# Reordering of the expert hidden layer and routing steps in the last token groups, with the freed score banks used for hidden activations

A Trainium2 kernel in Tile, reviewed for correctness before it was run.

## The reference

~~~python
import numpy as np
import jax
import jax.numpy as jnp
def _softmax(x, axis=-1):
    return jax.nn.softmax(x, axis=axis)
def _gelu(x):
    return jax.nn.gelu(x, approximate=True)
def _silu(x):
    return jax.nn.silu(x)
def _sigmoid(x):
    return jax.nn.sigmoid(x)
def _layernorm(x, axis=-1, eps=1e-05):
    m = jnp.mean(x, axis=axis, keepdims=True)
    v = jnp.var(x, axis=axis, keepdims=True)
    return (x - m) / jnp.sqrt(v + eps)
def _scatter_add(tgt, idx, src, axis=0):
    return tgt.at[idx].add(src)
def _segment_sum(src, seg, n):
    return jax.ops.segment_sum(src, seg, n)
kernel_name = 'mk_adaln_d1_jaxref_r4_191584'
def setup_inputs(seed: int=0):
    np.random.seed(seed)
    _w = jnp.asarray
    def _L0_attn_setup():
        import jax, jax.numpy as jnp
        import numpy as np
        D_MODEL = 256
        N_HEADS = 16
        D_HEAD = D_MODEL // N_HEADS
        EPS = 1e-06
        def _phi(x):
            return jax.nn.elu(x) + 1.0
        key = jax.random.key(seed)
        k1, k2, k3 = jax.random.split(key, 3)
        x = jax.random.normal(k1, (4, 1024, D_MODEL), dtype=jnp.float32)
        s = 1.0 / np.sqrt(D_MODEL)
        w_qkv = jax.random.uniform(k2, (3 * D_MODEL, D_MODEL), minval=-s, maxval=s, dtype=jnp.float32)
        w_out = jax.random.uniform(k3, (D_MODEL, D_MODEL), minval=-s, maxval=s, dtype=jnp.float32)
        return {'x': x, 'w_qkv': w_qkv, 'w_out': w_out}
    _L0_attn_in = _L0_attn_setup()
    def _L0_ffn_setup():
        import math
        import jax, jax.numpy as jnp
        import numpy as np
        D_MODEL = 256
        D_HIDDEN = 512
        N_EXPERTS = 8
        TOP_K = 2
        CAPACITY_FACTOR = 1.25
        def _moe_forward(x, w_router, w_gate, w_down):
            B, T, D = x.shape
            N = B * T
            xf = x.reshape(N, D)
            logits = xf.astype(jnp.float32) @ w_router.T
            gates = jax.nn.softmax(logits, axis=-1)
            topk_gates, topk_idx = jax.lax.top_k(gates, TOP_K)
            expert_mask = jax.nn.one_hot(topk_idx, N_EXPERTS, dtype=jnp.int32).sum(axis=1)
            capacity = math.ceil(N / N_EXPERTS * CAPACITY_FACTOR)
            position_in_expert = jnp.cumsum(expert_mask, axis=0) - 1
            expert_mask = expert_mask * (position_in_expert < capacity)
            keep = jnp.take_along_axis(expert_mask, topk_idx, axis=1) > 0
            topk_gates = topk_gates * keep
            topk_gates = topk_gates / (topk_gates.sum(axis=-1, keepdims=True) + 1e-06)
            hidden = jax.nn.silu(xf @ w_gate.T)
            combine = (topk_gates[:, :, None] * jax.nn.one_hot(topk_idx, N_EXPERTS, dtype=topk_gates.dtype)).sum(axis=1)
            y = jnp.zeros((N, D), dtype=x.dtype)
            for e in range(N_EXPERTS):
                y = y + combine[:, e:e + 1] * (hidden @ w_down[e].T)
            return y.reshape(B, T, D)
        key = jax.random.key(seed)
        k0, k1, k2, k3 = jax.random.split(key, 4)
        B, T = (2, 512)
        x = jax.random.normal(k0, (B, T, D_MODEL), dtype=jnp.float32)
        w_router = jax.random.normal(k1, (N_EXPERTS, D_MODEL), dtype=jnp.float32) * 0.02
        w_gate = jax.random.normal(k2, (D_HIDDEN, D_MODEL), dtype=jnp.float32) * 0.02
        w_down = jax.random.normal(k3, (N_EXPERTS, D_MODEL, D_HIDDEN), dtype=jnp.float32) * 0.02
        return {'x': x, 'w_router': w_router, 'w_gate': w_gate, 'w_down': w_down}
    _L0_ffn_in = _L0_ffn_setup()
    _L0_c = _w((lambda *s: np.random.randn(*s).astype(np.float32) * 0.05)(4, 256))
    _L0_wmod = _w((lambda *s: np.random.randn(*s).astype(np.float32) * 0.05)(256, 6 * 256) * 256 ** (-0.5))
    _d = {'L0_attn_x': _L0_attn_in['x'], 'L0_attn_w_qkv': _L0_attn_in['w_qkv'], 'L0_attn_w_out': _L0_attn_in['w_out'], 'L0_ffn_w_router': _L0_ffn_in['w_router'], 'L0_ffn_w_gate': _L0_ffn_in['w_gate'], 'L0_ffn_w_down': _L0_ffn_in['w_down'], 'L0_c': _L0_c, 'L0_wmod': _L0_wmod}
    _x0 = _d['L0_attn_x']
    _d['L0_attn_x'] = jax.random.normal(jax.random.fold_in(jax.random.key(seed), 1), (4, 2048, 256), dtype=_x0.dtype)
    del _x0
    return _d
def reference(L0_attn_x, L0_attn_w_qkv, L0_attn_w_out, L0_ffn_w_router, L0_ffn_w_gate, L0_ffn_w_down, L0_c, L0_wmod):
    def _L0_attn_ref(x, w_qkv, w_out):
        import jax, jax.numpy as jnp
        import numpy as np
        D_MODEL = 256
        N_HEADS = 16
        D_HEAD = D_MODEL // N_HEADS
        EPS = 1e-06
        def _phi(x):
            return jax.nn.elu(x) + 1.0
        B, L, D = x.shape
        H, dh = (N_HEADS, D_HEAD)
        qkv = jnp.einsum('bld,ed->ble', x, w_qkv)
        qkv = qkv.reshape(B, L, 3, H, dh).transpose(2, 0, 3, 1, 4)
        q, k, v = (_phi(qkv[0]), _phi(qkv[1]), qkv[2])
        qT = q.transpose(2, 0, 1, 3)
        kT = k.transpose(2, 0, 1, 3)
        vT = v.transpose(2, 0, 1, 3)
        S0 = jnp.zeros((B, H, dh, dh), dtype=x.dtype)
        z0 = jnp.zeros((B, H, dh), dtype=x.dtype)
        def step(carry, inp):
            S, z = carry
            q_t, k_t, v_t = inp
            S = S + k_t[..., :, None] * v_t[..., None, :]
            z = z + k_t
            num = jnp.einsum('bhde,bhd->bhe', S, q_t)
            den = jnp.maximum(jnp.sum(z * q_t, axis=-1, keepdims=True), EPS)
            return ((S, z), num / den)
        _, out = jax.lax.scan(step, (S0, z0), (qT, kT, vT))
        out = out.transpose(1, 0, 2, 3).reshape(B, L, D)
        return jnp.einsum('bld,ed->ble', out, w_out)
    def _L0_ffn_ref(x, w_router, w_gate, w_down):
        import math
        import jax, jax.numpy as jnp
        import numpy as np
        D_MODEL = 256
        D_HIDDEN = 512
        N_EXPERTS = 8
        TOP_K = 2
        CAPACITY_FACTOR = 1.25
        def _moe_forward(x, w_router, w_gate, w_down):
            B, T, D = x.shape
            N = B * T
            xf = x.reshape(N, D)
            logits = xf.astype(jnp.float32) @ w_router.T
            gates = jax.nn.softmax(logits, axis=-1)
            topk_gates, topk_idx = jax.lax.top_k(gates, TOP_K)
            expert_mask = jax.nn.one_hot(topk_idx, N_EXPERTS, dtype=jnp.int32).sum(axis=1)
            capacity = math.ceil(N / N_EXPERTS * CAPACITY_FACTOR)
            position_in_expert = jnp.cumsum(expert_mask, axis=0) - 1
            expert_mask = expert_mask * (position_in_expert < capacity)
            keep = jnp.take_along_axis(expert_mask, topk_idx, axis=1) > 0
            topk_gates = topk_gates * keep
            topk_gates = topk_gates / (topk_gates.sum(axis=-1, keepdims=True) + 1e-06)
            hidden = jax.nn.silu(xf @ w_gate.T)
            combine = (topk_gates[:, :, None] * jax.nn.one_hot(topk_idx, N_EXPERTS, dtype=topk_gates.dtype)).sum(axis=1)
            y = jnp.zeros((N, D), dtype=x.dtype)
            for e in range(N_EXPERTS):
                y = y + combine[:, e:e + 1] * (hidden @ w_down[e].T)
            return y.reshape(B, T, D)
        return _moe_forward(x, w_router, w_gate, w_down)
    x = L0_attn_x
    mod = (_silu(L0_c) @ L0_wmod).reshape(L0_c.shape[0], 6, 1, -1)
    sa, ca, ga, sb, cb, gb = (mod[:, 0], mod[:, 1], mod[:, 2], mod[:, 3], mod[:, 4], mod[:, 5])
    ga = (2 * (ga >= 0) - 1) * jnp.maximum(jnp.abs(ga), 0.25)
    gb = (2 * (gb >= 0) - 1) * jnp.maximum(jnp.abs(gb), 0.25)
    h = _layernorm(x, axis=-1) * (1 + ca) + sa
    x = x + ga * _L0_attn_ref(h, L0_attn_w_qkv, L0_attn_w_out)
    h = _layernorm(x, axis=-1) * (1 + cb) + sb
    x = x + gb * _L0_ffn_ref(h, L0_ffn_w_router, L0_ffn_w_gate, L0_ffn_w_down)
    return x
_drawn_inputs = setup_inputs
def setup_inputs(seed=0):
    import zlib
    import numpy as np
    out = dict(_drawn_inputs(seed))
    spreads = {}
    factors = {'L0_attn_w_qkv': 8.0,
     'L0_attn_w_out': 8.0,
     'L0_ffn_w_router': 5.86,
     'L0_ffn_w_gate': 5.214,
     'L0_ffn_w_down': 5.135,
     'L0_c': 4.64,
     'L0_wmod': 4.574}
    for name, (base, spread) in spreads.items():
        noise = np.random.default_rng([zlib.crc32(name.encode()), seed]).standard_normal(out[name].shape)
        drawn = base * np.exp(spread * noise) if base else spread * noise
        out[name] = jnp.asarray(drawn.astype(out[name].dtype))
    for name, factor in factors.items():
        out[name] = (out[name] * factor).astype(out[name].dtype)
    return out
~~~

## The kernel before

This version passed the check below.

Parts that the change does not touch are left out, as marked.

~~~python
import math
from contextlib import ExitStack
import concourse.bass as bass
import concourse.tile as tile
from concourse import mybir
from concourse.masks import make_identity, make_upper_triangular
from concourse._compat import with_exitstack
F32 = mybir.dt.float32
AF = mybir.ActivationFunctionType
ALU = mybir.AluOpType
AX = mybir.AxisListType
P = 128
NB, L, D = 4, 2048, 256
DH = 16
NE = 8
HID = 512
N = NB * L
CAP = math.ceil(N / NE * 1.25)
G = 512
NT = G // P
GPB = L // G
NH = D // P
HPH = P // DH
NF = HID // P
LN_EPS = 1e-5
DEN_EPS = 1e-6
GATE_EPS = 1e-6
I32 = mybir.dt.int32
SLOTS = NE * CAP
O_SMALL = D + NH * 32
O_CW, O_TOK, O_NB, W = HID, HID + NE, HID + NE + 4, HID + NE + 4 + NB
FAR = 65536.0
HB = 3
TPE = CAP // P
BLOCKS = [(0, TPE % 4)] * (TPE % 4 > 0) + [(i, 4) for i in range(TPE % 4, TPE, 4)]
@with_exitstack
def adaln_block(ctx: ExitStack, tc, x, wqkvT, woutT, wrT, wgT, wdT, cT, wmod, out):
    nc = tc.nc
    PSUM = bass.MemoryType.PSUM
    const = ctx.enter_context(tc.tile_pool(name="const", bufs=1))
    ps = ctx.enter_context(tc.tile_pool(name="ps", bufs=3, space=PSUM))
    tokens = ctx.enter_context(ExitStack())
    xpool = tokens.enter_context(tc.tile_pool(name="xpool", bufs=5))
    def bank(name):
        return ps.tile([P, 512], F32, tag="bank", name=name)
# ... lines 46 to 48 left out
    def load_x(g):
        xs[g] = xpool.tile([P, NT, D], F32, tag="x", name=f"x_{g}")
        nc.sync.dma_start(xs[g], xg[g])
    ident = const.tile([P, P], F32, name="ident")
    tri = const.tile([P, P], F32, name="tri")
    bd = const.tile([P, 2, DH], F32, name="bd")
    mod32 = const.tile([P, 32], F32, name="mod32")
    ones = const.tile([P, P], F32, name="ones")
    ones_g = const.tile([P, G], F32, name="ones_g")
    hsel = const.tile([P, HPH], F32, name="hsel")
    par = const.tile([P, 2], F32, name="par")
    tri8 = const.tile([P, NE, NE], F32, name="tri8")
    hpick = const.tile([P, NH, 32], F32, name="hpick")
    spread = const.tile([P, NH * HPH, DH], F32, name="spread")
    mhalf = const.tile([P, 2 * NT], F32, name="mhalf")
    vpads = [const.tile([P, NT, D // 32, 3, DH], F32, name=f"vpad{i}") for i in range(2)]
    slots = tc.dram_tile([SLOTS, W], F32, name="slots")
    mod_d = tc.dram_tile([NB, 2, D], F32, name="mod_d")
    free = const.tile([P, W], F32, name="free")
    tok0 = const.tile([P, NT], F32, name="tok0")
    cnt0 = const.tile([P, NE], F32, name="cnt0")
    last_slot = const.tile([P, NE], F32, name="last_slot")
    choice = const.tile([P, 2], F32, name="choice")
    wqkv_sb = const.tile([P, NH, 3 * D], F32, name="wqkv_sb")
    wout_sb = const.tile([P, NH, D], F32, name="wout_sb")
    wr_sb = const.tile([P, NH, NE], F32, name="wr_sb")
    wg_sb = const.tile([P, NH, HID], F32, name="wg_sb")
    wr32 = const.tile([P, NH, 32], F32, name="wr32")
    modc = const.tile([P, 4, NH, NB], F32, name="modc")
    modr = const.tile([P, NB, 2, D], F32, name="modr")
    ps_sc = tokens.enter_context(tc.tile_pool(name="ps_sc", bufs=1, space=PSUM))
    ps_o = tokens.enter_context(tc.tile_pool(name="ps_o", bufs=1, space=PSUM))
    w1 = tokens.enter_context(tc.tile_pool(name="w1", bufs=1))
    w2 = tokens.enter_context(tc.tile_pool(name="w2", bufs=2))
    w4 = tokens.enter_context(tc.tile_pool(name="w4", bufs=4))
    small = tokens.enter_context(tc.tile_pool(name="small", bufs=2))
    setup = ExitStack()
    sp = setup.enter_context(tc.tile_pool(name="setup", bufs=1))
# ... lines 87 to 133 left out
    c_sb = sp.tile([P, NH, NB], F32, name="c_sb")
    wmod_sb = sp.tile([P, NH, 6 * D], F32, name="wmod_sb")
    sc = sp.tile([P, NH, NB], F32, name="sc")
# ... lines 137 to 148 left out
    def silu_c():
        th = sp.tile([P, NH, NB], F32, name="th_c")
# ... lines 151 to 153 left out
    def modulation_columns(which, at):
        pc = bank(f"pc_{at}")
        for i, m in enumerate(which):
            for h in range(NH):
# ... lines 158 to 171 left out
    mod_rows = sp.tile([NB, 2, D], F32, name="mod_rows")
    def row_products(i, pair):
        pg = bank(f"pg_{i}")
        for n, m in enumerate(pair):
            for k in range(NH):
# ... lines 177 to 181 left out
    def gate_rows(pg):
        sgn = sp.tile([NB, 2 * D], F32, name="sgn")
        neg = sp.tile([NB, 2 * D], F32, name="neg")
# ... lines 185 to 194 left out
    def token_rows():
        setup.close()
        hpool = tokens.enter_context(tc.tile_pool(name="hpool", bufs=1))
        for i in range(HB):
            hr = hpool.tile([P, NT, W], F32, name=f"hrow{i}")
            nc.gpsimd.memset(hr[:, :, O_TOK:], 0.0)
            hrows.append(hr)
    def after(later, earlier):
        for e in earlier:
            tc.add_manual_dep(
# ... lines 205 to 211 left out
    G_ = {}
    def sums(g):
        xn = G_["xna", g] = w1.tile([P, NT, D], F32, tag="xna", name=f"xna_{g}")
        sm = small.tile([P, NT], F32, tag="suma", name=f"suma_{g}")
        for j in range(NT):
            nc.scalar.activation(xn[:, j, :], xs[g][:, j, :], AF.Identity, accum_out=sm[:, j : j + 1])
        nm = G_["nm"] = small.tile([P, 2 * NT], F32, tag="nm", name=f"nm_{g}")
        nc.gpsimd.tensor_scalar(nm[:, NT:], sm, -1.0 / D, None, ALU.mult)
    def second_moments(g):
        nm = G_.setdefault("nm", None)
        if nm is None:
            nm = G_["nm"] = small.tile([P, 2 * NT], F32, tag="nm", name=f"nm2_{g}")
        mv = small.tile([P, NT, 2], F32, tag="mvm", name=f"mvm_{g}")
        for j in range(NT):
            nc.vector.bn_aggr(mv[:, j, :], G_["stm"][:, j, :])
        ve = G_["ve"] = small.tile([P, 2 * NT], F32, tag="ve", name=f"ve_{g}")
        nc.gpsimd.tensor_scalar(ve[:, :NT], mv[:, :, 1], LN_EPS, None, ALU.add)
        nc.gpsimd.tensor_scalar(nm[:, :NT], mv[:, :, 0], -1.0, None, ALU.mult)
    def squares(a):
        xn, nm = G_["xna", a], G_["nm"]
        sq = G_["sq", a] = small.tile([P, NT], F32, tag="sqa", name=f"sqa_{a}")
# ... lines 233 to 237 left out
    def deviations(m, a):
        if a is not None and ("sq", a) not in G_:
            squares(a)
        nm = G_.pop("nm")
        ve = G_.pop("ve", None)
        lo, hi = 0 if m is not None else NT, 2 * NT if a is not None else NT
        if ve is None:
            ve = small.tile([P, 2 * NT], F32, tag="ve", name=f"vea_{a}")
        if a is not None:
            nc.gpsimd.tensor_scalar(ve[:, NT:], G_.pop(("sq", a)), 1.0 / D, LN_EPS, ALU.mult, ALU.add)
        rstd = small.tile([P, 2 * NT], F32, tag="rstd", name=f"rstd_{m}_{a}")
        nc.gpsimd.tensor_tensor(rstd[:, lo:hi], ve[:, lo:hi], mhalf[:, lo:hi], ALU.pow)
        nmr = small.tile([P, 2 * NT], F32, tag="nmr", name=f"nmr_{m}_{a}")
# ... lines 251 to 253 left out
    def stats(g, j, src):
        if j == 0:
            G_["stm"] = small.tile([P, NT, 6], F32, tag="stm", name=f"stm_{g}")
        nc.vector.bn_stats(G_["stm"][:, j, :], src[:, j, :])
    def spread_of(part, which="m"):
        g, j0, n = part
        st = G_["stm"]
        mv = small.tile([P, NT, 2], F32, tag="mvm", name=f"mvm_{g}_{j0}")
        for j in range(n):
            nc.vector.bn_aggr(mv[:, j, :], st[:, j0 + j, :])
        ve = small.tile([P, NT], F32, tag="vem", name=f"vem_{g}_{j0}")
        nc.gpsimd.tensor_scalar(ve[:, :n], mv[:, :n, 1], LN_EPS, None, ALU.add)
        rstd = small.tile([P, NT], F32, tag="rstdm", name=f"rstdm_{g}_{j0}")
        nc.gpsimd.tensor_tensor(rstd[:, :n], ve[:, :n], mhalf[:, :n], ALU.pow)
        nm = small.tile([P, NT], F32, tag="nmm", name=f"nmm_{g}_{j0}")
        nc.gpsimd.tensor_scalar(nm[:, :n], mv[:, :n, 0], -1.0, None, ALU.mult)
        nmr = small.tile([P, NT], F32, tag="nmrm", name=f"nmrm_{g}_{j0}")
        nc.gpsimd.tensor_tensor(nmr[:, :n], nm[:, :n], rstd[:, :n], ALU.mult)
        G_["ns", which] = nmr, rstd
    def normalise(part, which, src, dst):
        g, j0, n = part
        nmr, rstd = G_.pop(("ns", which))
        for j in range(n):
            nc.scalar.activation(
                dst[:, j0 + j, :], src[:, j0 + j, :], AF.Identity, bias=nmr[:, j : j + 1], scale=rstd[:, j : j + 1]
            )
    def to_features(part, which, m):
        g, j0, n = part
        b = g // GPB
        xn = G_.pop(("xna", g)) if which == "a" else G_["xnm", g]
        hT = w1.tile([P, NH, G], F32, tag=f"hT{which}", name=f"hT{which}_{g}_{j0}", bufs=1 if which == "a" else 2)
        for h in range(NH):
            pt = bank(f"pt{which}_{g}_{h}_{j0}")
            for j in range(n):
                nc.tensor.transpose(pt[:, j * P : (j + 1) * P], xn[:, j0 + j, h * P : (h + 1) * P], ident)
# ... lines 289 to 291 left out
            )
        G_[f"hT{which}", g if which == "a" else part] = hT
    def project(g, name, h, o, bufs, later=False):
        if h == 0:
            G_[name, g] = w2.tile([P, NH, G], F32, tag=name, name=f"{name}_{g}", bufs=bufs)
        hT, dst = G_["hTa", g], G_[name, g]
        pq = bank(f"p{name}_{g}_{h}")
        for k in range(NH):
            nc.tensor.matmul(
                pq, wqkv_sb[:, k, o + h * P : o + (h + 1) * P], hT[:, k, :], start=(k == 0), stop=(k == NH - 1)
            )
        ex = w2.tile([P, G], F32, tag="ex", name=f"ex{name}_{g}_{h}")
# ... lines 304 to 309 left out
    def finish_keys(g):
        for h in range(NH):
            kT, ex = G_["k", g], G_.pop(("ex", g, h))
            nc.vector.scalar_tensor_tensor(kT[:, h, :], ex, 1.0, kT[:, h, :], ALU.min, ALU.add)
    def values(g, j):
        hT, vp = G_["hTa", g], vpads[g % 2]
        pv = bank(f"pv_{g}_{j}")
        for i in range(2):
            for k in range(NH):
# ... lines 319 to 330 left out
    def keys_by_token(g):
        kT = G_["k", g]
        kk = G_["kk", g] = w2.tile([P, NT, NH, P], F32, tag="kk", name=f"kk_{g}")
        for j in range(0, NT, 2):
            pk = bank(f"pk_{g}_{j}")
            for i in range(2):
                for h in range(NH):
# ... lines 338 to 344 left out
    def running_keys(g, hs):
        kT = G_["k", g]
        if 0 in hs:
            G_["zc", g] = w2.tile([P, NH, G], F32, tag="zc", name=f"zc_{g}")
            G_["qs", g] = w2.tile([P, NH, G], F32, tag="qs", name=f"qs_{g}")
        zc = G_["zc", g]
        for h in hs:
            nc.vector.tensor_tensor_scan(
                zc[:, h, :], ones_g, kT[:, h, :],
                0.0 if g % GPB == 0 else G_["zc", g - 1][:, h, G - 1 : G],
                ALU.mult, ALU.add,
            )
            nc.gpsimd.tensor_tensor(G_["qs", g][:, h, :], zc[:, h, :], G_["q", g][:, h, :], ALU.mult)
    def denominators(g):
        zq = G_["qs", g]
        pd = bank(f"pd_{g}")[:, :P]
        for h in range(NH):
            for j in range(NT):
# ... lines 363 to 366 left out
        den = small.tile([P, P], F32, tag="den", name=f"den_{g}")
        nc.vector.tensor_scalar(den, pd, DEN_EPS, None, ALU.max)
        rden = small.tile([P, P], F32, tag="rden", name=f"rden_{g}")
# ... lines 370 to 372 left out
    def scaled_q(g):
        rden, qT = G_.pop(("rden", g)), G_.pop(("q", g))
        qs = G_["qs", g]
        pr = ps_sc.tile([P, 4, NH, 2, P], F32, tag="psc", name=f"pr_{g}")
# ... lines 377 to 389 left out
    def heads_apart(g, hs=tuple(range(NH))):
        qs = G_["qs", g]
        if 0 in hs:
            G_["qeo", g] = w2.tile([P, NH, 2, G], F32, tag="qeo", name=f"qeo_{g}")
# ... lines 394 to 397 left out
    def scores(g, j):
        kT, qeo = G_["k", g], G_["qeo", g]
        cols = slice(j * P, (j + 1) * P)
        psc = ps_sc.tile([P, 4, NH, 2, P], F32, tag="psc", name=f"psc_{g}_{j}")
        for h in range(NH):
            for a in range(4):
                r = 32 * a
                nc.tensor.matmul(
                    psc[:, a, h], kT[r : r + 32, h, cols], qeo[r : r + 32, h, :, cols],
                    start=True, stop=True,
                )
        for m in range(2):
            at = w4.tile([P, 2 * NH * 2, P], F32, tag="at", name=f"at_{g}_{j}_{m}")
            masked = nc.vector.tensor_tensor(
                at,
                psc[:, 2 * m : 2 * m + 2].rearrange("p i h q t -> p (i h q) t"),
                tri.unsqueeze(1).to_broadcast([P, 2 * NH * 2, P]),
                ALU.mult,
# ... lines 416 to 426 left out
                )
    def take_out(last, g, j):
        lo = 0 if last is not None else D
        hi = D + 32 * NH if g is not None else D
        both = w2.tile([P, D + 32 * NH], F32, tag="both", name=f"both_{g}_{j}")
        nc.scalar.copy(both[:, lo:hi], G_["po"][:, lo:hi])
        if last is not None:
            G_[("oT",) + last] = both[:, :D].rearrange("p (h t) -> p h t", h=NH)
        if g is None:
            return
        add = both[:, D:]
        if g % GPB == 0 and j == 0:
            G_["s_acc"] = add
        elif g % GPB == 0 and j == 1:
            s_acc = w1.tile([P, NH * 32], F32, tag="s_acc", name=f"s_acc_{g}")
            nc.gpsimd.tensor_tensor(s_acc, G_["s_acc"], add, ALU.add)
            G_["s_acc"] = s_acc
        else:
            nc.gpsimd.tensor_tensor(G_["s_acc"], G_["s_acc"], add, ALU.add)
        s_msk = w2.tile([P, NH, 2, DH], F32, tag="s_msk", name=f"s_msk_{g}_{j}")
        nc.gpsimd.tensor_tensor(
            s_msk, G_["s_acc"].rearrange("p (h q e) -> p h q e", h=NH, q=2),
            bd.unsqueeze(1).to_broadcast([P, NH, 2, DH]), ALU.mult,
        )
        G_["s_new"] = s_msk
    def out_bank(name):
        G_["po"] = ps_o.tile([P, 512], F32, tag="po", name=name)
    def from_state(g, j):
        out_bank(f"po_{g}_{j}")
        po = G_["po"]
        if g % GPB == 0 and j == 0:
            return
        for h in range(NH):
            for a in range(4):
                r = slice(32 * a, 32 * a + 32)
                nc.tensor.matmul(
                    po[r, h * P : (h + 1) * P], G_["s_old"][r, h].rearrange("p q e -> p (q e)"),
                    G_["qs", g][r, h, j * P : (j + 1) * P],
                    start=(h == 0), stop=False,
                )
    def attend(g, j):
        po, vp = G_["po"], vpads[g % 2]
        att = [G_.pop(("at", g, j, m)) for m in range(2)]
        first = g % GPB == 0 and j == 0
        for h in range(NH):
            for q in range(2):
                for a in range(4):
                    nc.tensor.matmul(
                        po[32 * a : 32 * a + 32, h * P : (h + 1) * P],
                        vp[:, j, h * 4 + a, q : q + 2, :],
                        att[a // 2][:, a % 2, h, q, :],
                        start=(first and q == 0),
                        stop=(q == 1 and (first or h == NH - 1)),
                    )
    def gated_out(b):
        wob = G_["wob", b] = w2.tile([P, NH, D], F32, tag="wob", name=f"wob_{b}")
        for h in range(NH):
            nc.gpsimd.tensor_tensor(wob[:, h, :], wout_sb[:, h, :], modr[:, b, 0, :], ALU.mult)
    def project_out(g, j):
        wob, oT, xt = G_["wob", g // GPB], G_.pop(("oT", g, j)), xs[g]
        pw = bank(f"pw_{g}_{j}")
        for h in range(NH):
            nc.tensor.matmul(pw[:, :D], oT[:, h, :], wob[:, h, :], start=(h == 0), stop=(h == NH - 1))
        nc.vector.tensor_tensor(xt[:, j, :], xt[:, j, :], pw[:, :D], ALU.add)
        stats(g, j, xt)
    to_slots, added = [], [[] for _ in range(NE + 1)]
    def second_norm(part):
        g, j0, n = part
        b, hr = g // GPB, hrows[g % HB]
        if j0 == 0:
            if g % GPB < HB:
                nc.gpsimd.memset(hr[:, :, O_NB:], 0.0)
                nc.gpsimd.memset(hr[:, :, O_NB + b], 1.0)
            nc.gpsimd.tensor_scalar(hr[:, :, O_TOK], tok0, float(g * G), None, ALU.add)
            G_["xnm", g] = w1.tile([P, NT, D], F32, tag="xnm", name=f"xnm_{g}")
        normalise(part, "m", xs[g], G_["xnm", g])
    def hidden(part, *tiles):
        g, j0, n = part
        hT, hr = G_["hTm", part], hrows[g % HB]
        for j in tiles:
            ph = bank(f"ph_{g}_{j0 + j}")
            for k in range(NH):
                nc.tensor.matmul(
                    ph, hT[:, k, j * P : (j + 1) * P], wg_sb[:, k, :], start=(k == 0), stop=(k == NH - 1)
                )
            th = w1.tile([P, HID], F32, tag="th", name=f"th_{g}_{j0 + j}")
            nc.scalar.activation(th, ph, AF.Tanh, scale=0.5)
            nc.vector.scalar_tensor_tensor(hr[:, j0 + j, :HID], th, 1.0, ph, ALU.add, ALU.mult)
    def logits(part):
        g, j0, n = part
        hT = G_["hTm", part]
        pl = bank(f"pl_{g}_{j0}")
        for k in range(NH):
            for j in range(n):
                nc.tensor.matmul(
                    pl[32 * j : 32 * j + 32, :P], wr32[:, k, :], hT[:, k, j * P : (j + 1) * P],
                    start=(k == 0), stop=(k == NH - 1),
                )
        lgT = small.tile([P, P], F32, tag="lgT", name=f"lgT_{g}_{j0}")
        nc.scalar.copy(lgT[: 32 * n, :], pl[: 32 * n, :P])
        G_["lgT", part] = lgT
    state = {}
    def logits_by_token(part, beside=False):
        g, j0, n = part
        lt = G_["po"][:, O_SMALL : O_SMALL + P] if beside else bank(f"lt_{g}_{j0}")
        G_["lt", part] = lt
        nc.tensor.transpose(lt[:, : 32 * n], G_.pop(("lgT", part))[: 32 * n, :], ident[: 32 * n, : 32 * n])
    def exponentials(part):
        g, j0, n = part
        if ("lt", part) not in G_:
            logits_by_token(part)
        lt = G_.pop(("lt", part))
        lg = lt[:, : 32 * n].rearrange("p (j e) -> p j e", j=n)[:, :, :NE]
        def tile_(name, shape, **kw):
            return small.tile([P, NT] + shape, F32, tag=name, name=f"{name}_{g}_{j0}", **kw)[:, :n]
        def wide(t):
            return t.unsqueeze(2).to_broadcast([P, n, NE])
        mx = tile_("mx", [])
        nc.vector.tensor_reduce(mx, lg, AX.X, ALU.max)
        gt_ = tile_("gates", [NE])
        nc.vector.tensor_tensor(gt_, lg, wide(mx), ALU.subtract)
        nc.scalar.activation(gt_, gt_, AF.Exp)
        G_["gates", part] = gt_
    def ranks(part, count=nc.gpsimd, meanwhile=None):
        if ("gates", part) not in G_:
            exponentials(part)
        if meanwhile is not None:
            meanwhile()
        g, j0, n = part
        gt_ = G_.pop(("gates", part))
        def tile_(name, shape, **kw):
            return small.tile([P, NT] + shape, F32, tag=name, name=f"{name}_{g}_{j0}", **kw)[:, :n]
        def wide(t):
            return t.unsqueeze(2).to_broadcast([P, n, NE])
        sm = tile_("sm", [])
        nc.vector.tensor_reduce(sm, gt_, AX.X, ALU.add)
        nc.vector.reciprocal(sm, sm)
        nc.vector.tensor_tensor(gt_, gt_, wide(sm), ALU.mult)
        shape = [P, n, NE, NE]
        other = gt_.unsqueeze(2).to_broadcast(shape)
        own = gt_.unsqueeze(3).to_broadcast(shape)
        ahead = tile_("ahead", [NE, NE], bufs=1)
        nc.vector.tensor_tensor(ahead, other, own, ALU.is_gt)
        tie = tile_("tie", [NE, NE], bufs=1)
        nc.vector.tensor_tensor(tie, other, own, ALU.is_equal)
        nc.vector.tensor_tensor(tie, tie, tri8.unsqueeze(1).to_broadcast(shape), ALU.mult)
        nc.vector.tensor_tensor(ahead, ahead, tie, ALU.add)
        mask = tile_("mask", [NE])
        rank = tile_("rank", [NE])
        nc.vector.tensor_reduce(rank, ahead, AX.X, ALU.add)
        nc.vector.tensor_scalar(mask, rank, 1.5, None, ALU.is_lt)
        cnt = small.tile([P, NT + 1, NE], F32, tag="cnt", name=f"cnt_{g}_{j0}")
        if "cnt" not in state:
            count.tensor_copy(cnt[:, 0, :], cnt0)
        else:
            count.tensor_copy(cnt[:, 0, :], state["cnt"])
        for j in range(n):
# ... lines 584 to 586 left out
    def positions(part):
        g, j0, n = part
        gt_, mask, rank, cnt = G_["route", part]
        pp = bank(f"pp_{g}_{j0}")
        nc.tensor.matmul(pp[:, : n * NE], tri, mask.rearrange("p j e -> p (j e)"), start=True, stop=False)
        nc.tensor.matmul(
            pp[:, : n * NE], ones, cnt[:, :n, :].rearrange("p j e -> p (j e)"), start=False, stop=True
        )
        pos = small.tile([P, NT * NE], F32, tag="pos", name=f"pos_{g}_{j0}")
        nc.scalar.copy(pos[:, : n * NE], pp[:, : n * NE])
        G_["pos", part] = pos
    def dispatch(part):
        g, j0, n = part
        gt_, mask, rank, cnt = G_.pop(("route", part))
        hr, pp = hrows[g % HB], G_.pop(("pos", part))[:, : n * NE]
        def tile_(name, shape):
            return small.tile([P, NT] + shape, F32, tag=name, name=f"{name}_{g}_{j0}")[:, :n]
# ... lines 604 to 619 left out
        idx = small.tile([P, 2, NT], I32, tag="idx", name=f"idx_{g}_{j0}")
        sel = small.tile([P, 2, NT, NE], F32, tag="sel", name=f"sel_{g}_{j0}")[:, :, :n, :]
        own_slot = small.tile([P, 2, NT], F32, tag="own_slot", name=f"own_slot_{g}_{j0}")
# ... lines 623 to 631 left out
    def free_slots(i, then):
        for e in range(NE):
# ... lines 634 to 636 left out
            after(init, [then])
    def send(part, lo, hi):
        g, j0, n = part
        idx, hr = G_["idx", part], hrows[g % HB]
# ... lines 641 to 654 left out
    def load_weights(e):
        wds[e] = e3.tile([P, NF, D], F32, tag="wd", name=f"wd_{e}")
        nc.scalar.dma_start(wds[e], wdT[:, e * D : (e + 1) * D].rearrange("(f p) d -> p f d", p=P))
    def load_rows(b):
        e, i, n = blocks[b]
        rows[b] = e7.tile([P, 4, W], F32, tag="rows", name=f"rows_{b}")
        at = e * CAP + i * P
        src = slots[at : at + n * P, :].rearrange("(j p) w -> p j w", p=P)
        if b == 0:
            for j in range(n):
                load = (nc.scalar if j % 2 else nc.sync).dma_start(rows[b][:, j, :HID], src[:, j, :HID])
                after(load, to_slots)
            after(nc.sync.dma_start(rows[b][:, :n, HID:], src[:, :, HID:]), to_slots)
            return
        load = nc.sync.dma_start(rows[b][:, :n, :], src)
        after(load, to_slots)
    def numbers(b):
        e, i, n = blocks[b]
        toks[b] = e7.tile([P, 4], I32, tag="tok", name=f"tok_{b}")
        nc.vector.tensor_copy(toks[b][:, :n], rows[b][:, :n, O_TOK])
    def tile_features(b, j):
        if j == 0:
            hids[b] = e2.tile([P, NF, G], F32, tag="hid", name=f"hid_{b}")
        pt = bank(f"pte_{b}_{j}")
        for f in range(NF):
            nc.tensor.transpose(pt[:, f * P : (f + 1) * P], rows[b][:, j, f * P : (f + 1) * P], ident)
        nc.scalar.copy(hids[b][:, :, j * P : (j + 1) * P], pt.rearrange("p (f t) -> p f t", t=P))
    gbs = {}
    def select_gb(b, j):
        gs = gbs[b, j] = e3.tile([P, D], F32, tag="gbs", name=f"gb_{b}_{j}")
# ... lines 685 to 689 left out
    def down(b, j):
        e, i, n = blocks[b]
        pe = ps_e.tile([P, 512], F32, tag="pe", name=f"pe_{b}_{j}")
# ... lines 693 to 697 left out
        y = e7.tile([P, D], F32, tag="y", name=f"y_{b}_{j}")
        nc.vector.scalar_tensor_tensor(
            y, pe[:, :D], rows[b][:, j, O_CW + e : O_CW + e + 1], gbs.pop((b, j)),
            ALU.mult, ALU.mult,
        )
# ... lines 703 to 714 left out
    NG = N // G
    ET = mybir.EngineType
    with tc.manual_schedule(engines={ET.PE, ET.Activation, ET.DVE, ET.Pool}):
        def first_norm(g):
            G_["xna", g] = w1.tile([P, NT, D], F32, tag="xna", name=f"xna_{g}")
# ... lines 720 to 729 left out
        for vp in vpads:
            nc.vector.memset(vp, 0.0)
        to_features((0, 0, NT), "a", 0)
        constants_spread()
        free_slots(0, project(0, "k", 0, D, 2))
        project(0, "k", 1, D, 2)
        project(0, "q", 0, 0, 1)
        running_keys(0, (0,))
        project(0, "q", 1, 0, 1)
        running_keys(0, (1,))
        first_norm(1)
        values(0, 0)
        gates = row_products(0, (2, 5))
        constants_last()
        normalise((1, 0, NT), "a", xs[1], G_["xna", 1])
        denominators(0)
        values(0, 2)
        scaled_q(0)
        heads_apart(0)
        gate_rows(gates)
        to_features((1, 0, NT), "a", 0)
        free_slots(1, keys_by_token(0))
        out_bank("po_first")
        last = None
        for s in range(NG * NT + 1):
            g, j = divmod(s, NT)
            tail = s >= (NG - 1) * NT
            nxt = g + 1 if g + 1 < NG else None
            nrm = g + 2 if g + 2 < NG else None
            far = g + 3 if g + 3 < NG else None
            prv = (g - 1, 0, NT) if g >= 1 and not tail else None
            old = (g - 2, 0, NT) if g >= 2 and not tail else None
            early = g == NG - 2
            def done(last=last):
                if last is not None:
                    project_out(*last)
                    if last[1] == NT - 1:
                        added[0].append(nc.sync.dma_start(og[last[0]], xs[last[0]]))
            if g < NG:
                masked = scores(g, j)
                if 4 + s < TPE:
                    free_slots(4 + s, masked)
            if prv is not None and j == (2 if early else 3):
                logits(prv)
            if prv is not None and j == 2 and not early:
                second_norm(prv)
            if not tail and j == 0 and s > 0 and nrm is not None:
                squares(nrm)
            if not tail and j == 3 and far is not None:
                sums(far)
            if last is not None:
                attend(*last)
            grow = g < NG and not (g % GPB == GPB - 1 and j == NT - 1)
            if grow:
                keep_state(g, j)
            if last is not None or grow:
                take_out(last, g if grow else None, j)
            if tail:
                p13, p14 = (NG - 3, 0, NT), (NG - 2, 0, NT)
                p15a, p15b = (NG - 1, 0, 2), (NG - 1, 2, 2)
                t = s - (NG - 1) * NT
                if t == 0:
                    done()
                    spread_of(p14)
                    positions(p13)
                    dispatch(p13)
                    hidden(p13, 2, 3)
                elif t == 1:
                    second_norm(p14)
                    done()
                    send(p13, 0, 4)
                elif t == 2:
                    to_features(p14, "m", 2)
                    done()
                    logits(p14)
                    send(p13, 4, 6)
                    spread_of(p15a)
                    send(p13, 6, 8)
                    hidden(p14, 0)
                    exponentials(p14)
                    second_norm(p15a)
                elif t == 3:
                    done()
                    hidden(p14, 1)
                    ranks(p14)
                    to_features(p15a, "m", 2)
                else:
                    done()
                    spread_of(p15b)
                    positions(p14)
                    logits(p15a)
                    logits_by_token(p15a)
                    dispatch(p14)
                    send(p14, 0, 4)
                    hidden(p14, 2, 3)
                    second_norm(p15b)
                    to_features(p15b, "m", 2)
                    ranks(p15a, nc.vector)
                    logits(p15b)
                    logits_by_token(p15b)
                    hidden(p15a, 0, 1)
                    positions(p15a)
                    exponentials(p15b)
                    hidden(p15b, 0, 1)
                    dispatch(p15a)
                    send(p14, 4, 8)
                    send(p15a, 0, 4)
                    ranks(p15b, nc.vector)
                    positions(p15b)
                    dispatch(p15b)
                    send(p15b, 0, 4)
            if old is not None and j == 3 and not early:
                send(old, 0, 3)
            if s == 0:
                free_slots(2, project(1, "k", 0, D, 2))
                free_slots(3, project(1, "k", 1, D, 2))
                gated_out(0)
                sums(2)
                load_x(3)
            elif s == 2:
                modulation_columns((3, 4), 2)
                token_rows()
            if tail:
                pass
            elif j == 0:
                if g >= 3:
                    send((g - 3, 0, NT), 3, 6)
                if nxt is not None:
                    project(nxt, "q", 0, 0, 1)
                done()
                if prv is not None:
                    second_moments(prv[0])
                if nxt is not None:
                    project(nxt, "q", 1, 0, 1)
                if nrm is not None or prv is not None:
                    deviations(g - 1 if prv is not None else None, nrm)
                if nxt is not None:
                    running_keys(nxt, (0,))
                if old is not None:
                    hidden(old, 0)
            elif j == 1:
                if nxt is not None:
                    keys_by_token(nxt)
                if early:
                    second_norm(prv)
                done()
                if old is not None:
                    positions(old)
                if nxt is not None:
                    running_keys(nxt, (1,))
                if nrm is not None:
                    normalise((nrm, 0, NT), "a", xs[nrm], G_["xna", nrm])
                if nxt is not None:
                    values(nxt, 0)
                    values(nxt, 2)
                if old is not None:
                    hidden(old, 1)
                if early:
                    hidden(old, 2, 3)
                    to_features(prv, "m", 2)
                    dispatch(old)
                if g + 4 < NG:
                    load_x(g + 4)
            elif j == 2:
                if g >= 3:
                    send((g - 3, 0, NT), 6, 8)
                if nxt is not None:
                    denominators(nxt)
                if early:
                    logits_by_token(prv)
                    send(old, 0, 4)
                if nrm is not None:
                    to_features((nrm, 0, NT), "a", 0)
                done()
                if old is not None and not early:
                    hidden(old, 2)
                if nxt is not None:
                    scaled_q(nxt)
                if early:
                    ranks(prv)
                elif old is not None:
                    dispatch(old)
                if prv is not None and not early:
                    to_features(prv, "m", 2)
            else:
                if nxt is not None:
                    heads_apart(nxt, (0,))
                if nrm is not None:
                    project(nrm, "k", 0, D, 2, later=True)
                if nxt is not None:
                    heads_apart(nxt, (1,))
                if old is not None and not early:
                    hidden(old, 3)
                if prv is not None and not early:
                    logits_by_token(prv, beside=True)
                    ranks(prv, meanwhile=done)
                else:
                    done()
                if early:
                    send(old, 4, 8)
                    hidden(prv, 0, 1)
                if nrm is not None:
                    project(nrm, "k", 1, D, 2, later=True)
                if nrm is not None:
                    finish_keys(nrm)
                if g % GPB == GPB - 1 and g + 1 < NG:
                    gated_out(g // GPB + 1)
            last = None
            if g < NG:
                from_state(g, j)
                G_["s_old"] = G_.get("s_new")
                last = (g, j)
    tokens.close()
    ps_e = ctx.enter_context(tc.tile_pool(name="ps_e", bufs=5, space=PSUM))
    e2 = ctx.enter_context(tc.tile_pool(name="e2", bufs=2))
    e3 = ctx.enter_context(tc.tile_pool(name="e3", bufs=3))
    e7 = ctx.enter_context(tc.tile_pool(name="e7", bufs=7))
    nb, per = len(blocks), len(BLOCKS)
    with tc.manual_schedule(engines={ET.PE, ET.Activation, ET.DVE, ET.Pool}):
        for e in range(2):
            load_weights(e)
        for b in range(2 * per):
            load_rows(b)
        for b in range(2):
            numbers(b)
        tiles = [(b, j) for b in range(nb) for j in range(blocks[b][2])]
        for t in tiles[:2]:
            tile_features(*t)
            select_gb(*t)
        for i, (b, j) in enumerate(tiles):
            if j == 0 and b >= per and b % per == 0 and b + per < nb:
                load_weights(blocks[b + per][0])
                for k in range(per):
                    load_rows(b + per + k)
            down(b, j)
            if i + 2 < len(tiles):
                tile_features(*tiles[i + 2])
                select_gb(*tiles[i + 2])
            if j == 0 and b + 2 < nb:
                numbers(b + 2)
def kernel(L0_attn_x, L0_attn_w_qkv, L0_attn_w_out, L0_ffn_w_router, L0_ffn_w_gate, L0_ffn_w_down, L0_c, L0_wmod):
    import numpy as np
    import concourse.bacc as bacc
    from concourse.bass_utils import run_bass_kernel_spmd
    def arr(a):
        return np.ascontiguousarray(np.asarray(a))
    ins = {
        "x": arr(L0_attn_x).reshape(N, D),
        "wqkvT": arr(np.asarray(L0_attn_w_qkv).T),
        "woutT": arr(np.asarray(L0_attn_w_out).T),
        "wrT": arr(np.asarray(L0_ffn_w_router).T),
        "wgT": arr(np.asarray(L0_ffn_w_gate).T),
        "wdT": arr(np.asarray(L0_ffn_w_down).transpose(2, 0, 1)).reshape(HID, NE * D),
        "cT": arr(np.asarray(L0_c).T),
        "wmod": arr(L0_wmod),
    }
    nc = bacc.Bacc("TRN2", target_bir_lowering=False, num_devices=1)
    aps = [
        nc.dram_tensor(f"in_{name}_dram", a.shape, mybir.dt.from_np(a.dtype), kind="ExternalInput").ap()
        for name, a in ins.items()
    ]
    o = nc.dram_tensor("out_0_dram", (N, D), F32, kind="ExternalOutput").ap()
# ... lines 992 to 996 left out
~~~

## The change

The change spreads the hidden-layer matmuls of the last groups more evenly, so that PE has work while the routing chains of groups 14 and 15 run on the other engines. Once the last scores have been read, their four PSUM banks are taken as one tile. `hidden` can then write into those banks through a new `banks` argument instead of competing for the three shared ones. In group 14, two hidden tiles of group 12 move from trip 1 to trip 2, and in the tail the normalisation, features and logits of the final half group are started earlier.

~~~diff
--- before.py
+++ after.py
@@ -499,13 +499,13 @@
                 nc.gpsimd.memset(hr[:, :, O_NB + b], 1.0)
             nc.gpsimd.tensor_scalar(hr[:, :, O_TOK], tok0, float(g * G), None, ALU.add)
             G_["xnm", g] = w1.tile([P, NT, D], F32, tag="xnm", name=f"xnm_{g}")
         normalise(part, "m", xs[g], G_["xnm", g])
-    def hidden(part, *tiles):
+    def hidden(part, *tiles, banks=None):
         g, j0, n = part
         hT, hr = G_["hTm", part], hrows[g % HB]
         for j in tiles:
-            ph = bank(f"ph_{g}_{j0 + j}")
+            ph = bank(f"ph_{g}_{j0 + j}") if banks is None else banks.pop(0)
             for k in range(NH):
                 nc.tensor.matmul(
                     ph, hT[:, k, j * P : (j + 1) * P], wg_sb[:, k, :], start=(k == 0), stop=(k == NH - 1)
                 )
@@ -804,38 +804,42 @@
                     logits(p14)
                     send(p13, 4, 6)
                     spread_of(p15a)
                     send(p13, 6, 8)
-                    hidden(p14, 0)
                     exponentials(p14)
                     second_norm(p15a)
+                    hidden(p14, 0)
                 elif t == 3:
                     done()
-                    hidden(p14, 1)
+                    to_features(p15a, "m", 2)
                     ranks(p14)
-                    to_features(p15a, "m", 2)
                 else:
                     done()
                     spread_of(p15b)
+                    free_banks = ps_sc.tile([P, 4, HID], F32, tag="psc", name="ph_last")
+                    banks = [free_banks[:, i % 4, :] for i in range(7)]
                     positions(p14)
                     logits(p15a)
                     logits_by_token(p15a)
                     dispatch(p14)
+                    second_norm(p15b)
+                    hidden(p14, 1, banks=banks)
                     send(p14, 0, 4)
-                    hidden(p14, 2, 3)
-                    second_norm(p15b)
+                    exponentials(p15a)
                     to_features(p15b, "m", 2)
+                    hidden(p14, 2, banks=banks)
                     ranks(p15a, nc.vector)
                     logits(p15b)
                     logits_by_token(p15b)
-                    hidden(p15a, 0, 1)
+                    hidden(p14, 3, banks=banks)
+                    send(p14, 4, 8)
                     positions(p15a)
                     exponentials(p15b)
-                    hidden(p15b, 0, 1)
+                    hidden(p15a, 0, 1, banks=banks)
                     dispatch(p15a)
-                    send(p14, 4, 8)
                     send(p15a, 0, 4)
                     ranks(p15b, nc.vector)
+                    hidden(p15b, 0, 1, banks=banks)
                     positions(p15b)
                     dispatch(p15b)
                     send(p15b, 0, 4)
             if old is not None and j == 3 and not early:
@@ -884,9 +888,8 @@
                     values(nxt, 2)
                 if old is not None:
                     hidden(old, 1)
                 if early:
-                    hidden(old, 2, 3)
                     to_features(prv, "m", 2)
                     dispatch(old)
                 if g + 4 < NG:
                     load_x(g + 4)
@@ -900,12 +903,14 @@
                     send(old, 0, 4)
                 if nrm is not None:
                     to_features((nrm, 0, NT), "a", 0)
                 done()
-                if old is not None and not early:
+                if old is not None:
                     hidden(old, 2)
                 if nxt is not None:
                     scaled_q(nxt)
+                if early:
+                    hidden(old, 3)
                 if early:
                     ranks(prv)
                 elif old is not None:
                     dispatch(old)
~~~

## The check

The check is the build for the chip, then a run in the instruction-level simulator with its race detector on. The run must end, and the outputs must be finite and agree with the reference within bounds. The ways it can end:

A. it passes
B. a data race: two accesses to the same memory (SBUF, PSUM or DRAM) that nothing orders, a PSUM bank conflict among them
C. a semaphore race: a wait that different increments can meet, or an increment or clear that is not ordered with a wait and can change what the wait sees
D. deadlock or hang: instructions wait on each other for ever, whether the build finds the cycle, the simulator stops, or the run times out
E. NaN or inf turns up in an output or on the way
F. wrong values: finite, but they differ from the reference by more than the check allows
G. a read of memory that was never written or still holds another tile's data, or an access out of bounds
H. the build refuses the kernel: no space, an operand or instruction that the hardware rules do not allow, or a check of the builder such as low-precision accumulation
I. the chip stops the program with an error

## The review, before the run

**Feature tiles `hTm`: the place of least trust.** `to_features` allocates `hT` with `tag=f"hT{which}"` and `bufs=1 if which == "a" else 2`. There are therefore two slots for the tokens' second-norm features, and the diff leaves that line alone. A slot comes free only after every reader of its tile, which means `logits` and all `hidden` calls of that part.

Slot use with NG = 16:
- Groups 12 and 13 hold the two slots during g = 14. `to_features(prv)` at j = 1 now precedes `hidden(old, 2)` and `hidden(old, 3)`. That is still two live tiles, because group 11 finished during g = 13.
- At t = 2, p14 takes a slot. Groups 12 and 13 have both been read out, the latter by `hidden(p13, 2, 3)` at t = 0.
- At t = 3, p15a takes the other slot.
- At t = 4, `to_features(p15b, "m", 2)` needs a third tile. p14 is still to be read by `hidden(p14, 2, banks=banks)` and `hidden(p14, 3, banks=banks)`. p15a is still to be read by `hidden(p15a, 0, 1, banks=banks)`. All of these come later in the code.

The old order ran `hidden(p14, 2, 3)` before `to_features(p15b, ...)`, so p14's slot was free by then.

The new order might still work if PE could reach p14's last reader. The loop stands under `tc.manual_schedule(engines={ET.PE, ET.Activation, ET.DVE, ET.Pool})`, so PE keeps code order. After the p15b transposes, PE runs:
1. `hidden(p14, 2)`, whose matmuls can run;
2. `logits(p15b)`, which reads p15b's `hT`;
3. `logits_by_token(p15b)`;
4. `hidden(p14, 3)`, the last reader of p14.

The write of p15b's `hT` waits for p14's slot, which waits for step 4. Step 4 stands behind step 2 on PE, and step 2 waits for that write. The cycle closes whichever engine does the copy out of PSUM. The other slot is no escape, since p15a's `hidden` comes later still. Three live tiles on two slots is a deadlock that the build should report.

**The borrowed score banks.** `ps_sc.tile([P, 4, HID])` is 8 KiB per partition, the same as the other `psc` tiles, so four banks. The PSUM total stays 3 + 4 + 1 = 8. Each `free_banks[:, i % 4, :]` is exactly one bank. The list has 7 entries and the pops are 1 + 1 + 1 + 2 + 2 = 7. The earlier `psc` tile is last read by the mask multiply of `scores(15, 3)` at s = 63, before s = 64. Reuse of a bank at entries 4 to 6 is a write after a read within one tile, which is tracked. Safe.

**Rows sent before they are filled.** The old tail sent `(p14, 0, 4)` before `hidden(p14, 2, 3)` and passed, so items 0–3 are tiles 0 and 1. The new code keeps this: `hidden(p14, 1)` precedes `send(p14, 0, 4)`, and `hidden(p14, 3)` precedes `send(p14, 4, 8)`. In g = 14, `send(old, 0, 4)` needs tiles 0 and 1, written at j = 0 and j = 1; `send(old, 4, 8)` at j = 3 follows tiles 2 and 3. Safe.

**`hrows` ring of three.** Group 15 reuses group 12's rows at t = 2, after group 12's sends at g = 14, j = 3. Safe.

**`xnm`, one buffer.** `second_norm(p15a)` follows `to_features(p14)`, and p15b fills its own half of the same tile. The `("ns", "m")` entry is set and popped in pairs. Safe.

**Small tiles with two buffers.** `exponentials(p15a)` follows `dispatch(p14)`, and `exponentials(p15b)` leaves two `gates` tiles live. `idx` for p14 is sent before `dispatch(p15a)`. Safe.

**Shared `bank` slots.** `exponentials(p15a)` now reads its logits before p15b's transposes, which lowers the pressure on the three banks.

**Numerics.** No arithmetic changes.

Chances: A 4%, B 1%, C 0.5%, D 91%, E 0.5%, F 1%, G 0.5%, H 1%, I 0.5%.

Forecast: D

## The result

The version deadlocked.

~~~text
DeadlockException: Deadlock detected!
Tile hTm_15_2_8009 (needed by I-8013, InstActivation from kernel.py::289) is waiting for a slot of tag 'hTm' of pool 'w1' (bufs=2); all of that tag's slots are held by hTm_14_0_7765, hTm_15_0_7879.
If the tiles on a line above must be live at the same time, raise bufs= for their tag or give some of them another tag.
  line 997, in kernel: with tile.TileContext(nc) as tc:
~~~

## The repair

A later version passed the same check. Against the failing version:

~~~diff
--- before.py
+++ after.py
@@ -275,19 +275,23 @@
         nmr, rstd = G_.pop(("ns", which))
         for j in range(n):
             nc.scalar.activation(
                 dst[:, j0 + j, :], src[:, j0 + j, :], AF.Identity, bias=nmr[:, j : j + 1], scale=rstd[:, j : j + 1]
             )
     def to_features(part, which, m):
         g, j0, n = part
         b = g // GPB
         xn = G_.pop(("xna", g)) if which == "a" else G_["xnm", g]
-        hT = w1.tile([P, NH, G], F32, tag=f"hT{which}", name=f"hT{which}_{g}_{j0}", bufs=1 if which == "a" else 2)
+        if g == NG - 1 and j0 > 0:
+            hT = w2.tile([P, NH, G], F32, tag="q", name=f"hT{which}_{g}_{j0}", bufs=1)
+        else:
+            bufs = 1 if which == "a" else 2
+            hT = w1.tile([P, NH, G], F32, tag=f"hT{which}", name=f"hT{which}_{g}_{j0}", bufs=bufs)
         for h in range(NH):
             pt = bank(f"pt{which}_{g}_{h}_{j0}")
             for j in range(n):
                 nc.tensor.transpose(pt[:, j * P : (j + 1) * P], xn[:, j0 + j, h * P : (h + 1) * P], ident)
             nc.scalar.activation(
                 hT[:, h, : n * P], pt[:, : n * P], AF.Identity,
                 bias=modc[:, m, h, b : b + 1], scale=modc[:, m + 1, h, b : b + 1],
             )
         G_[f"hT{which}", g if which == "a" else part] = hT
~~~

## Why

**The fault.** `to_features` takes its second-norm feature tiles from one tag: `tag=f"hT{which}"` with `bufs=1 if which == "a" else 2`. Tag `hTm` therefore has two slots, and a slot is free again only after the last reader of its tile. The readers of a part's tile are `logits` and every `hidden` call of that part.

The change moved part of group 14's hidden work behind the feature step of the last half group. That made three `hTm` tiles live at once.

**Order of events.** With NG = 16 and NT = 4, the tail's `else` branch is s = 64, t = 4.
- p14 takes one slot at t = 2 and p15a takes the other at t = 3. Groups 12 and 13 have been read out by then.
- At t = 4 the code reaches `to_features(p15b, "m", 2)`. Its activation writes `hT` for the first time, so it must obtain a slot. This is the waiter: `hTm_15_2_8009`, needed by an `InstActivation` at kernel.py::289.
- Both holders still have readers later in the code. For `hTm_14_0_7765` they are `hidden(p14, 2, banks=banks)` and `hidden(p14, 3, banks=banks)`. For `hTm_15_0_7879` it is `hidden(p15a, 0, 1, banks=banks)`.

A waiter ahead of the holder's last reader is not yet a cycle, because PE could run on while ACT waits. PE stands under `tc.manual_schedule(...)`, and its code order after p15b's transposes is:
1. `hidden(p14, 2, ...)`, whose matmuls need nothing from the waiter;
2. `logits(p15b)`, which reads p15b's `hT`;
3. `logits_by_token(p15b)`;
4. `hidden(p14, 3, ...)`, the last reader of p14.

The activation waits for step 4 to release p14's slot. Step 4 stands behind step 2 on PE, and step 2 waits for the activation. p15a's slot gives no way out, since its `hidden` comes after step 4.

In the earlier version `hidden(p14, 2, 3)` stood before `to_features(p15b, "m", 2)`. p14's last reader then preceded the third allocation, and two slots sufficed.

**The repair.** The lines that matter are `if g == NG - 1 and j0 > 0:` and the `w2.tile(... tag="q" ... bufs=1)` under it. The condition holds only for p15b, so p15b no longer asks for an `hTm` slot, and p14 and p15a keep the two that exist.

The borrowed slot is idle by then. The last `q` tile belongs to group 15: it is projected at g = 14, j = 0, and `scaled_q(nxt)` pops it at j = 2. Nothing projects `q` in the tail. The shape is the same `[P, NH, G]` and the tag already had one buffer, so no SBUF is added.

Readers find the tile through `G_["hTm", part]`, which still points to it. This is a cure: the third live tile has memory of its own, and the wait edge is gone. The `else` branch with the `bufs` variable only restates the old allocation.

The repair leaves the reordering and the seven borrowed bank slices as they were, and that version passed. The bank slices were not the fault; the new order failed because it needed a third slot.

**Not run.** Raising `hTm` to three buffers costs 4 KiB per partition, and the listing does not show whether that fits. Moving `hidden(p14, 3, ...)` ahead of `logits(p15b)` should also break the cycle.

**Not settled.** The message names the waiter and the holders but not PE's wait. That part follows from code order and the manual schedule.

## On a chip

The tool stopped on leaving the `TileContext`, so no program from this version reached a chip. Had the same waits been emitted, PE and ACT would have waited on each other for ever; the Trainium skill's page "Debugging Trainium Hangs" lists an unsatisfiable set of waits among the causes of a hang. Without the slot wait, by the code, the result depends on the slot, since p15b has two tiles and writes `hT[:, h, : n * P]`, columns 0 to 255. In p15a's slot these are features that p15a still had to feed to `hidden`; in p14's slot they belong to tiles 0 and 1, whose readers come earlier on PE. Tile holds a slot for the whole tile, so it waits in both cases.

## The review in hindsight

The review was right in letter and cause. The deciding step was counting live `hTm` tiles part by part to t = 4: "Three live tiles on two slots is a deadlock that the build should report." It also did not stop at the count. It listed PE's order after p15b's transposes and showed that `logits(p15b)` stands between the waiter and `hidden(p14, 3)`, which is what turns a wait into a cycle.

The tool's message names the same waiter and the same two holders. It adds that the blocked write is an activation, which the review had left open with "whichever engine does the copy out of PSUM"; the copy's lines were not printed then.

The repaired version keeps the bank list and the new order and passed, which agrees with the places the review closed as safe. One premise, "so PE keeps code order", rests on the name `manual_schedule`; the result agrees with it but does not prove it separately.

## What to carry to other kernels

When work is moved later to fill an idle engine, list the tiles that work still reads and recount the live tiles of each tag at every allocation it now stands behind. Compare the count with `bufs`, even if the allocation line is not in the diff. If the count is too high, take each holder in turn and, where the engine that reads it last keeps code order, walk that order from the blocked write to that last reader. An instruction between them that needs the blocked tile, or, where the blocked write's engine keeps code order too, work queued behind the blocked write on its engine, keeps that slot from coming free; if this holds for every holder, it is a deadlock. A slot of the same shape whose last reader is already past, under a tag with no tile still to come, can take the extra tile without more memory, as the passing version did.
